# A change to a kernel

A Trainium2 kernel in Tile for eight cores. Each change is traced through the code before it is run; then its result is given, and at the end why.

## The inputs

From the reference program:

~~~python
kernel_name = 'mk_adaln_d1_jaxref_r4_26d60f'
~~~

The reference program's inputs, by name, type and shape, before any split over the cores:

~~~text
L0_attn_X: bfloat16 [2, 1024, 512]
L0_attn_W_in: bfloat16 [512, 1536]
L0_attn_b_in: bfloat16 [1536]
L0_attn_W_out: bfloat16 [512, 512]
L0_attn_b_out: bfloat16 [512]
L0_attn_gamma: bfloat16 [512]
L0_attn_beta: bfloat16 [512]
L0_ffn_gate_w: bfloat16 [512, 8]
L0_ffn_w_gate: bfloat16 [8, 512, 352]
L0_ffn_w_up: bfloat16 [8, 512, 352]
L0_ffn_w_down: bfloat16 [8, 352, 512]
L0_ffn_sw_gate: bfloat16 [512, 704]
L0_ffn_sw_up: bfloat16 [512, 704]
L0_ffn_sw_down: bfloat16 [704, 512]
L0_c: bfloat16 [2, 512]
L0_wmod: bfloat16 [512, 3072]
~~~

## The kernel

This version passes the check below.

~~~python
import numpy as np
import ml_dtypes
import concourse.bass as bass
from concourse import mybir
AF = mybir.ActivationFunctionType
ALU = mybir.AluOpType
F32 = mybir.dt.float32
BF = mybir.dt.bfloat16
U32 = mybir.dt.uint32
GROUPS = [list(range(8))]
def input_shard_spec():
    return {
        "L0_attn_X": ("core_a", ("core_b", "hbm"), None),
        "L0_c": ("core_a", None),
    }
def _core_table():
    tab = np.zeros((8, 128, 544), np.float32)
    inv = 1.0 / 10000.0 ** (np.arange(0, 256, 2, dtype=np.float32) / np.float32(256))
    for r in range(8):
        for t in range(2):
            pos = (r % 4) * 256 + t * 128 + np.arange(128, dtype=np.float32)
            ang = (pos[:, None] * inv[None, :]).astype(np.float32)
            tab[r, :, t * 128 : (t + 1) * 128] = np.cos(ang)
            tab[r, :, 256 + t * 128 : 256 + (t + 1) * 128] = np.sin(ang)
        b = r // 4
        tab[r, :, 512 + 16 * b : 512 + 16 * b + 16] = 1.0
    return tab.astype(ml_dtypes.bfloat16)
def _shared_table():
    tab = np.zeros((128, 512), np.float32)
    tab[:, 0:128] = np.eye(128)
    tab[:, 128:256] = np.triu(np.ones((128, 128)), 1)
    tab[:, 256:384] = 1.0
    tab[:, 384:512] = np.arange(128)[None, :]
    return tab.astype(ml_dtypes.bfloat16)
def kernel(tc, ins, outs):
    nc = tc.nc
    X, Win, b_in = ins["L0_attn_X"], ins["L0_attn_W_in"], ins["L0_attn_b_in"]
    Wout, b_out = ins["L0_attn_W_out"], ins["L0_attn_b_out"]
    gamma, beta = ins["L0_attn_gamma"], ins["L0_attn_beta"]
    c_in, wmod = ins["L0_c"], ins["L0_wmod"]
    out = outs[0]
    core_tab = nc.inline_tensor(_core_table(), name="core_tab")
    sh_tab = nc.inline_tensor(_shared_table(), name="sh_tab")
    def sync_after(later, earlier):
        tc.add_manual_dep(
            later.ins, earlier.ins.name,
            mybir.DependencyInfo(mybir.DependencyClass.Sync, mybir.DependencyReason.DATA),
            reason="loads behind the exchange",
        )
    with (
        tc.sbuf_pool(name="w", bufs=1) as wp,
        tc.psum_pool(name="ps", bufs=4) as pp,
        tc.psum_pool(name="kv", bufs=4) as kvp,
    ):
        def bank(dt=F32):
            return pp.tile([128, 512 if dt == F32 else 1024], dt, tag="ps", name="ps")
        def kbank():
            return kvp.tile([128, 512], F32, tag="kv", name="kv")
        engs = {mybir.EngineType.PE, mybir.EngineType.Activation, mybir.EngineType.DVE, mybir.EngineType.Pool, mybir.EngineType.SP}
        with tc.sbuf_pool(name="a", bufs=1) as ap, tc.sbuf_pool(name="r", bufs=2) as rp, tc.manual_schedule(engines=engs):
            warm = ap.tile([1, 2], F32, name="warm")
            nc.vector.memset(warm[:], 0.0)
            nc.scalar.activation(warm[:, 1:2], warm[:, 0:1], AF.Silu)
            aall = ap.tile([128, 8, 4], F32, name="aall")
            coll = tc.collective(replica_groups=GROUPS, shared_outs=[aall[:]], sems=1)
            cc = coll.__enter__()
            (recv,) = cc.sems
            x = ap.tile([128, 2, 512], BF, name="x")
            xv = X[0].rearrange("(t p) d -> p t d", p=128)
            cT = ap.tile([128, 4], BF, name="cT")
            nc.scalar.dma_start(out=cT[:], in_=c_in[0, :].rearrange("(p j) -> p j", j=4))
            for t in range(2):
                nc.sync.dma_start(out=x[:, t, :], in_=xv[:, t, :])
            sht = wp.tile([128, 512], BF, name="sht")
            nc.scalar.dma_start(out=sht[:], in_=sh_tab[:, :])
            gbr = ap.tile([8, 128], BF, name="gbr")
            nc.scalar.dma_start(out=gbr[0:4, :], in_=gamma[:].rearrange("(k p) -> k p", p=128))
            nc.scalar.dma_start(out=gbr[4:8, :], in_=beta[:].rearrange("(k p) -> k p", p=128))
            wms = [ap.tile([128, 4, n], BF, name=f"wm{i}") for i, n in enumerate((1024, 512, 1024, 512))]
            wmo = (0, 1024, 1536, 2560)
            def wmcol(i):
                g = (0, 0, 1, 2, 2, 3)[i]
                return wms[g], i * 512 - wmo[g]
            wmv = wmod[:, :].rearrange("(p j) n -> p j n", j=4)
            for j in range(2):
                nc.sync.dma_start(out=wms[0][:, 2 * j : 2 * j + 2, :], in_=wmv[:, 2 * j : 2 * j + 2, 0:1024])
            winq = ap.tile([128, 4, 512], BF, name="winq")
            win = [ap.tile([128, 1024], BF, name=f"win{k}") for k in range(4)]
            winv = Win[:, :].rearrange("(k p) n -> p k n", p=128)
            nc.sync.dma_start(out=win[0][:], in_=winv[:, 0, 512:1536])
            nc.sync.dma_start(out=wms[1][:], in_=wmv[:, :, 1024:1536])
            for k in range(1, 4):
                nc.sync.dma_start(out=win[k][:], in_=winv[:, k, 512:1536])
            pid = nc.sync.partition_id()
            tab = ap.tile([128, 544], BF, name="tab")
            nc.sync.dma_start(out=tab[:], in_=core_tab[bass.ds(pid, 1), :, :].rearrange("o p n -> p (o n)"))
            nc.sync.dma_start(out=winq[:], in_=winv[:, :, 0:512])
            wout = ap.tile([128, 4, 512], BF, name="wout")
            nc.sync.dma_start(out=wout[:, 0:2, :], in_=Wout[0:256, :].rearrange("(p k) n -> p k n", k=2))
            nc.sync.dma_start(out=wout[:, 2:4, :], in_=Wout[256:512, :].rearrange("(k p) n -> p k n", p=128))
            nc.sync.dma_start(out=wms[2][:], in_=wmv[:, :, 1536:2560])
            late = []
            swg = wp.tile([128, 4, 1408], BF, name="swg")
            nc.sync.dma_start(out=swg[:, :, 0:704], in_=ins["L0_ffn_sw_gate"][:, :].rearrange("(k p) n -> p k n", p=128))
            nc.sync.dma_start(out=swg[:, :, 704:1408], in_=ins["L0_ffn_sw_up"][:, :].rearrange("(k p) n -> p k n", p=128))
            swd = wp.tile([128, 6, 512], BF, name="swd")
            nc.sync.dma_start(out=swd[:, 0:5, :], in_=ins["L0_ffn_sw_down"][0:640, :].rearrange("(k p) n -> p k n", p=128))
            nc.sync.dma_start(out=swd[64:128, 5, :], in_=ins["L0_ffn_sw_down"][640:704, :])
            heat = ap.tile([128, 512], BF, name="heat")
            nc.vector.memset(heat[:], 0.0)
            nhalf = ap.tile([128, 2], F32, name="nhalf")
            nc.vector.memset(nhalf[:], -0.5)
            gbt = ap.tile([128, 4, 33], BF, name="gbt")
            nc.vector.memset(gbt[:], 0.0)
            inv512 = ap.tile([128, 1], BF, name="inv512")
            nc.vector.memset(inv512[:], 1.0 / 512)
            ms = ap.tile([128, 2, 33], BF, name="ms")
            nc.vector.memset(ms[:], 0.0)
            one4 = ap.tile([1, 132], BF, name="one4")
            nc.vector.memset(one4[:], 1.0)
            hot33 = ap.tile([1, 33], BF, name="hot33")
            nc.vector.memset(hot33[:], 0.0)
            nc.vector.memset(hot33[:, 32:33], 1.0)
            ef = ap.tile([128, 8], F32, name="ef")
            nc.vector.memset(ef[:], float(np.e))
            def heater(n):
                hot = bank()
                for _ in range(n):
                    nc.tensor.matmul(hot[:], heat[:, 0:128], heat[:], start=True, stop=True)
            heater(10)
            brow = ap.tile([1, 1536], BF, name="brow")
            nc.gpsimd.dma_start(out=brow[:], in_=b_in[:].rearrange("(o n) -> o n", o=1))
            bor = ap.tile([1, 512], BF, name="bor")
            nc.gpsimd.dma_start(out=bor[:], in_=b_out[:].rearrange("(o n) -> o n", o=1))
            gw = ap.tile([128, 4, 8], BF, name="gw")
            nc.gpsimd.dma_start(out=gw[:], in_=ins["L0_ffn_gate_w"][:, :].rearrange("(k p) e -> p k e", p=128))
            cos = tab[:, 0:256].rearrange("p (t n) -> p t n", t=2)
            sin = tab[:, 256:512].rearrange("p (t n) -> p t n", t=2)
            amask = tab[:, 512:544].rearrange("p (s c) -> p s c", s=8)
            idb = sht[:, 0:128]
            onesb = sht[:, 256:384]
            cs = ap.tile([128, 4], BF, name="cs")
            nc.scalar.activation(cs[:], cT[:], AF.Silu)
            csr = ap.tile([128, 4, 128], BF, name="csr")
            nc.scalar.copy(csr[:], cs[:].rearrange("p (j o) -> p j o", o=1).broadcast_to([128, 4, 128]))
            def bcast(ps, i, js):
                w, o = wmcol(i)
                for j in js:
                    nc.tensor.matmul(ps[:], csr[:, j, :], w[:, j, o : o + 512], start=j == 0, stop=j == 3)
                return ps
            def cols(ps, off, i, js, first, last):
                w, o = wmcol(i)
                for j in js:
                    for q in range(4):
                        nc.tensor.matmul(ps[:, off + q : off + q + 1], w[:, j, o + q * 128 : o + q * 128 + 128], cs[:, j : j + 1], start=first and j == 0 and q == 0, stop=last and j == 3 and q == 3)
            def plus_one(ps, off):
                nc.tensor.matmul(ps[:, off : off + 4], one4[:, 0:128], one4[:, 128:132], start=False, stop=False)
            def rstd(mv, name):
                v = ap.tile([128, 2], F32, name=name + "v")
                r = ap.tile([128, 2], F32, name=name + "r")
                nc.vector.tensor_scalar(v[:], mv[:, :, 1], 1e-5, None, op0=ALU.add)
                nc.gpsimd.tensor_tensor(r[:], v[:], nhalf[:], op=ALU.pow)
                return r
            def stats(src, name):
                mv = ap.tile([128, 2, 2], F32, name=name + "mv")
                st = rp.tile([128, 2, 6], F32, name="st")
                for t in range(2):
                    nc.vector.bn_stats(st[:, t, :], src[:, t, :])
                for t in range(2):
                    nc.vector.bn_aggr(mv[:, t, :], st[:, t, :])
                return mv, rstd(mv, name)
            mv1, r1 = stats(x, "s1")
            pgb = bank(BF)
            nc.tensor.transpose(pgb[:, 0:8], gbr[:], idb[0:8, 0:8])
            pcol = bank()
            cols(pcol, 4, 1, (0, 1), True, False)
            cols(pcol, 0, 0, (0, 1), False, False)
            plus_one(pcol, 4)
            pca, psa = kbank(), kbank()
            bcast(pca, 1, (0, 1))
            bcast(psa, 0, (0, 1))
            sb = [None, None]
            def sbstart(i):
                sb[i] = bank()
                nc.tensor.matmul(sb[i][0:33, :], hot33[:], brow[:, 512 + i * 512 : 1024 + i * 512], start=True, stop=False)
            sbstart(0)
            z = ap.tile([128, 2, 512], BF, name="z", tag="t2a")
            for t in range(2):
                nc.vector.tensor_scalar(z[:, t, :], x[:, t, :], mv1[:, t, 0:1], r1[:, t : t + 1], op0=ALU.subtract, op1=ALU.mult)
            g32 = ap.tile([128, 8], F32, name="g32")
            nc.vector.tensor_copy(g32[:], pgb[:, 0:8])
            nc.gpsimd.tensor_scalar(gbt[:, :, 0], g32[:, 0:4], -1.0, None, op0=ALU.mult)
            nc.gpsimd.tensor_copy(gbt[:, :, 32], g32[:, 4:8])
            nm1 = ap.tile([128, 2], F32, name="nm1")
            nc.vector.scalar_tensor_tensor(nm1[:], mv1[:, :, 0], -1.0, r1[:], op0=ALU.mult, op1=ALU.mult)
            hb = ap.tile([128, 2, 512], F32, name="hb", tag="t4a")
            for t in range(2):
                nc.scalar.activation(hb[:, t, :], x[:, t, :], AF.Identity, bias=nm1[:, t : t + 1], scale=r1[:, t : t + 1])
            pz = []
            for kk in range(2):
                p = bank(BF)
                for t in range(2):
                    for k2 in range(2):
                        k = kk * 2 + k2
                        nc.tensor.transpose(p[:, k2 * 256 + t * 128 : k2 * 256 + t * 128 + 128], z[:, t, k * 128 : k * 128 + 128], idb)
                pz.append(p)
            cols(pcol, 4, 1, (2, 3), False, False)
            cols(pcol, 0, 0, (2, 3), False, True)
            mc = ap.tile([128, 4, 4], F32, name="mc")
            pc2 = pcol[:, 0:8].rearrange("p (a k) -> p a k", a=2)
            nc.vector.tensor_tensor(mc[:, 2:4, :], pc2, g32[:, 0:4].rearrange("p (o k) -> p o k", o=1).broadcast_to([128, 2, 4]), op=ALU.mult)
            nc.vector.tensor_copy(mc[:, 0:2, :], pc2)
            bcast(pca, 1, (2, 3))
            bcast(psa, 0, (2,))
            nc.tensor.matmul(psa[:], one4[:, 0:128], bor[:], start=False, stop=False)
            bcast(psa, 0, (3,))
            hg = ap.tile([128, 4, 256], BF, name="hg", tag="t2d")
            hT = ap.tile([128, 4, 256], BF, name="hT", tag="t2c")
            ca1 = ap.tile([128, 512], F32, name="ca1")
            sab = ap.tile([128, 512], F32, name="sab")
            def hmake(dst, a, b, k):
                src = pz[k // 2][:, (k % 2) * 256 : (k % 2) * 256 + 256]
                if k < 2:
                    nc.scalar.activation(dst[:, k, :], src, AF.Identity, bias=mc[:, b, k : k + 1], scale=mc[:, a, k : k + 1])
                else:
                    nc.vector.tensor_scalar(dst[:, k, :], src, mc[:, a, k : k + 1], mc[:, b, k : k + 1], op0=ALU.mult, op1=ALU.add)
            for k in range(4):
                hmake(hg, 3, 2, k)
            for k in range(4):
                hmake(hT, 1, 0, k)
            nc.scalar.activation(ca1[:], pca[:], AF.Identity, bias=1.0)
            hsq = ap.tile([128, 4, 256], BF, name="hsq", tag="t2b")
            for k in (1, 0):
                nc.vector.tensor_tensor(hsq[:, 2 * k : 2 * k + 2, :], hT[:, 2 * k : 2 * k + 2, :], hT[:, 2 * k : 2 * k + 2, :], op=ALU.mult)
            nc.vector.tensor_copy(sab[:], psa[:])
            def hbmake(t):
                nc.gpsimd.tensor_tensor(hb[:, t, :], hb[:, t, :], ca1[:], op=ALU.mult)
                nc.gpsimd.tensor_tensor(hb[:, t, :], hb[:, t, :], sab[:], op=ALU.add)
            hbmake(0)
            kv = [[kbank() for _ in range(2)] for _ in range(2)]
            def split(ap2, i):
                return (
                    ap2[:, 512 * i : 512 * i + 256].rearrange("p (n e) -> p e n", e=2),
                    ap2[:, 512 * i + 256 : 512 * i + 512],
                )
            def sbrow(i, k):
                nc.tensor.matmul(sb[i][0:33, :], gbt[:, k, :], win[k][:, i * 512 : i * 512 + 512], start=False, stop=k == 3)
            def kvmm(k):
                for t in range(2):
                    for i in range(2):
                        for h, rhs in enumerate(split(win[k][:], i)):
                            nc.tensor.matmul(kv[t][i][:, h * 256 : h * 256 + 256], hg[:, k, t * 128 : t * 128 + 128], rhs, start=k == 0 and h == 0, stop=False)
            sbstart(1)
            sbrow(0, 0)
            sbrow(1, 0)
            kvmm(0)
            sbrow(0, 1)
            sbrow(1, 1)
            kvmm(1)
            psS = bank()
            for t in range(2):
                for m, src in ((0, hT), (1, hsq)):
                    for k2 in range(4):
                        nc.tensor.matmul(psS[:, 2 * m + t : 2 * m + t + 1], src[:, k2, t * 128 : t * 128 + 128], inv512[:], start=k2 == 0, stop=k2 == 3)
            s4 = ap.tile([128, 2, 2], F32, name="s4")
            nc.vector.tensor_copy(s4[:], psS[:, 0:4].rearrange("p (m t) -> p m t", m=2))
            msq = ap.tile([128, 2], F32, name="msq")
            nc.vector.tensor_tensor(msq[:], s4[:, 0, :], s4[:, 0, :], op=ALU.mult)
            var = ap.tile([128, 2], F32, name="var")
            nc.vector.scalar_tensor_tensor(var[:], s4[:, 1, :], 1e-5, msq[:], op0=ALU.add, op1=ALU.subtract)
            r2 = ap.tile([128, 2], F32, name="r2")
            nc.gpsimd.tensor_tensor(r2[:], var[:], nhalf[:], op=ALU.pow)
            nc.vector.tensor_copy(ms[:, :, 0], s4[:, 0, :])
            hbmake(1)
            sbrow(0, 2)
            sbrow(1, 2)
            kvmm(2)
            nc.vector.tensor_tensor(ms[:, :, 32], var[:], r2[:], op=ALU.mult)
            sbrow(0, 3)
            sbrow(1, 3)
            psM = bank()
            for t in range(2):
                nc.tensor.matmul(psM[0:33, t * 128 : t * 128 + 128], ms[:, t, :], idb, start=True, stop=True)
            mrows = ap.tile([33, 256], BF, name="mrows")
            nc.scalar.copy(mrows[:], psM[0:33, 0:256])
            kvmm(3)
            sbr = ap.tile([33, 1536], BF, name="sbr")
            nc.scalar.copy(sbr[:, 512:1024], sb[0][0:33, :])
            nc.vector.tensor_copy(sbr[:, 1024:1536], sb[1][0:33, :])
            for t in range(2):
                for i in (1, 0):
                    if t == 1 and i == 1:
                        pga = bank()
                        cols(pga, 0, 2, (0, 1, 2, 3), True, True)
                    for h, rhs in enumerate(split(sbr[:, :], 1 + i)):
                        nc.tensor.matmul(kv[t][i][:, h * 256 : h * 256 + 256], mrows[:, t * 128 : t * 128 + 128], rhs, start=False, stop=h == 1)
            base = ap.tile([128, 2, 512], F32, name="base")
            def basemake(t, eng):
                eng.tensor_tensor(base[:, t, :], hb[:, t, :], ga[:], op=ALU.mult)
                eng.tensor_tensor(base[:, t, :], base[:, t, :], x[:, t, :], op=ALU.add)
            sbq = bank()
            nc.tensor.matmul(sbq[0:33, :], hot33[:], brow[:, 0:512], start=True, stop=False)
            for k in range(4):
                nc.tensor.matmul(sbq[0:33, :], gbt[:, k, :], winq[:, k, :], start=False, stop=k == 3)
            qT = ap.tile([128, 4, 256], BF, name="qT")
            qsl = [slice(0, 256, 2), slice(1, 256, 2), slice(256, 384), slice(384, 512)]
            pqs = [bank(), bank()]
            for c in range(4):
                for k in range(4):
                    nc.tensor.matmul(pqs[c // 2][:, (c % 2) * 256 : (c % 2) * 256 + 256], winq[:, k, qsl[c]], hg[:, k, :], start=k == 0 and c % 2 == 0, stop=False)
            psA = bank()
            nrm = ap.tile([128, 2, 2], F32, name="nrm")
            Ps, P1s, ws = [], [], []
            for t in range(2):
                ks = ap.tile([128, 2, 512], BF, name=f"ks{t}")
                nc.scalar.copy(ks[:, 1, :], kv[t][1][:])
                nc.vector.tensor_copy(ks[:, 0, :], kv[t][0][:])
                if t == 0:
                    gcol = ap.tile([128, 4, 4], F32, name="gcol")
                    nc.scalar.activation(gcol[:, 0, :], pga[:, 0:4], AF.Copy, scale=2.0)
                    nc.scalar.activation(gcol[:, 2, :], pga[:, 0:4], AF.Abs, scale=2.0)
                    ghl = ap.tile([128, 2, 4], BF, name="ghl")
                    gd = ap.tile([128, 2, 4, 128], BF, name="gd")
                    nc.gpsimd.tensor_scalar(gcol[:, 1, :], gcol[:, 0, :], 0.0, -0.5, op0=ALU.is_ge, op1=ALU.add)
                    nc.gpsimd.tensor_scalar(gcol[:, 3, :], gcol[:, 2, :], 0.5, None, op0=ALU.max)
                    nc.gpsimd.tensor_tensor(gcol[:, 2, :], gcol[:, 3, :], gcol[:, 1, :], op=ALU.mult)
                    nc.gpsimd.tensor_copy(ghl[:, 0, :], gcol[:, 2, :])
                    nc.gpsimd.tensor_tensor(ghl[:, 1, :], gcol[:, 2, :], ghl[:, 0, :], op=ALU.subtract)
                for i in (1, 0):
                    junk = rp.tile([128, 512], BF, name="junk")
                    nc.scalar.activation(junk[:], ks[:, i, :], AF.Square, scale=2.0 if i == 0 else 1.0, accum_out=nrm[:, t, i : i + 1])
                U = rp.tile([128, 2, 128], BF, name="U")
                W = rp.tile([128, 2, 128], BF, name="W")
                P = ap.tile([128, 512], BF, name=f"P{t}")
                P1 = ap.tile([128, 128], BF, name=f"P1{t}")
                cb2 = cos[:, t : t + 1, :].broadcast_to([128, 2, 128])
                sb2 = sin[:, t : t + 1, :].broadcast_to([128, 2, 128])
                nc.vector.tensor_tensor(U[:], ks[:, :, 0:128], cb2, op=ALU.mult)
                nc.vector.tensor_tensor(W[:], ks[:, :, 128:256], sb2, op=ALU.mult)
                nc.vector.tensor_tensor(P[:], ks[:, 0, :], ks[:, 1, :], op=ALU.mult)
                nc.vector.tensor_tensor(U[:], U[:], W[:], op=ALU.subtract)
                nc.vector.tensor_tensor(P1[:], U[:, 0, :], U[:, 1, :], op=ALU.mult)
                pr = rp.tile([128, 1], F32, name="pr")
                nc.gpsimd.tensor_tensor(pr[:], nrm[:, t, 0:1], nrm[:, t, 1:2], op=ALU.mult)
                w = ap.tile([128, 2], BF, name=f"w{t}")
                nc.gpsimd.tensor_tensor(w[:, 0:1], pr[:], nhalf[:, 0:1], op=ALU.pow)
                nc.gpsimd.tensor_scalar(w[:, 1:2], w[:, 0:1], -1.0, None, op0=ALU.mult)
                if t == 0:
                    for a in range(2):
                        nc.gpsimd.tensor_tensor(
                            gd[:, a, :, :],
                            ghl[:, a, :].rearrange("p (k o) -> p k o", o=1).broadcast_to([128, 4, 128]),
                            idb.rearrange("p (o n) -> p o n", o=1).broadcast_to([128, 4, 128]),
                            op=ALU.mult,
                        )
                if t == 1:
                    pgr = bank()
                    for a in range(2):
                        nc.tensor.matmul(pgr[:], onesb, gd[:, a, :, :].rearrange("p k n -> p (k n)"), start=a == 0, stop=a == 1)
                acc_terms = [
                    (0, P1[:], w[:, 0:1]), (1, P[:, 0:128], w[:, 0:1]), (1, P[:, 128:256], w[:, 0:1]),
                    (2, P[:, 256:384], w[:, 0:1]), (3, P[:, 384:512], w[:, 0:1]), (1, P1[:], w[:, 1:2]),
                ]
                for i, (c, l, r) in enumerate(acc_terms):
                    nc.tensor.matmul(psA[:, c : c + 1], l, r, start=t == 0 and i == 0, stop=t == 1 and i == 5)
            nc.scalar.copy(sbr[:, 0:512], sbq[0:33, :])
            gah = ap.tile([128, 512], BF, name="gah")
            nc.scalar.copy(gah[:], pgr[:])
            ga = ap.tile([128, 512], F32, name="ga")
            nc.scalar.copy(ga[:], pgr[:])
            for c in range(4):
                nc.tensor.matmul(pqs[c // 2][:, (c % 2) * 256 : (c % 2) * 256 + 256], sbr[:, qsl[c]], mrows[:], start=False, stop=c % 2 == 1)
            amine = ap.tile([128, 4], F32, name="amine")
            acopy = nc.vector.tensor_scalar(amine[:], psA[:, 0:4], 0.125, None, op0=ALU.add)
            cc.remote_dma_broadcast_einops(aall[:], amine[:], remote_sem=recv, repeat="R p f -> S p R f")
            cc.wait_inc(recv, 16, acquire=[aall[:]])
            coll.__exit__(None, None, None)
            woutg = ap.tile([128, 4, 512], BF, name="woutg")
            def woutmake(c):
                nc.vector.tensor_tensor(woutg[:, c, :], wout[:, c, :], gah[:], op=ALU.mult)
            basemake(1, nc.gpsimd)
            for i in range(2):
                nc.scalar.copy(qT[:, i * 2 : i * 2 + 2, :], pqs[i][:].rearrange("p (a n) -> p a n", a=2))
            wgu, wdn = [], []
            for e in range(8):
                g = wp.tile([128, 4, 704], BF, name=f"wgu{e}")
                d = wp.tile([128, 3, 512], BF, name=f"wdn{e}")
                late.append(nc.sync.dma_start(out=g[:, :, 0:352], in_=ins["L0_ffn_w_gate"][e].rearrange("(k p) n -> p k n", p=128)))
                if e == 0:
                    sync_after(late[0], acopy)
                nc.sync.dma_start(out=g[:, :, 352:704], in_=ins["L0_ffn_w_up"][e].rearrange("(k p) n -> p k n", p=128))
                nc.sync.dma_start(out=d[:, 0:2, :], in_=ins["L0_ffn_w_down"][e, 0:256, :].rearrange("(k p) n -> p k n", p=128))
                nc.sync.dma_start(out=d[32:128, 2, :], in_=ins["L0_ffn_w_down"][e, 256:352, :])
                wgu.append(g)
                wdn.append(d)
                if e == 0:
                    nc.sync.dma_start(out=wms[3][:], in_=wmv[:, :, 2560:3072])
            pcol2 = bank()
            cols(pcol2, 4, 4, (0, 1, 2, 3), True, False)
            plus_one(pcol2, 4)
            cols(pcol2, 0, 3, (0, 1, 2, 3), False, True)
            mc2 = ap.tile([128, 2, 4], F32, name="mc2")
            nc.scalar.copy(mc2[:], pcol2[:, 0:8].rearrange("p (a k) -> p a k", a=2))
            gw32 = ap.tile([128, 4, 8], F32, name="gw32")
            nc.gpsimd.tensor_tensor(gw32[:], gw[:], mc2[:, 1, :].rearrange("p (k o) -> p k o", o=1).broadcast_to([128, 4, 8]), op=ALU.mult)
            gwhl = ap.tile([128, 4, 16], BF, name="gwhl")
            nc.gpsimd.tensor_copy(gwhl[:, :, 0:8], gw32[:])
            nc.gpsimd.tensor_tensor(gwhl[:, :, 8:16], gw32[:], gwhl[:, :, 0:8], op=ALU.subtract)
            sbb = ap.tile([128, 4, 128], BF, name="sbb")
            nc.gpsimd.tensor_copy(sbb[:], mc2[:, 0, :].rearrange("p (k o) -> p k o", o=1).broadcast_to([128, 4, 128]))
            heater(2)
            nc.gpsimd.memset(swd[0:64, 5, :], 0.0)
            for e in range(8):
                nc.gpsimd.memset(wdn[e][0:32, 2, :], 0.0)
            for c in range(4):
                woutmake(c)
            am = ap.tile([128, 8, 4], F32, name="am")
            nc.vector.tensor_tensor(am[:], aall[:], amask, op=ALU.mult)
            A = ap.tile([128, 4], F32, name="A")
            nc.vector.tensor_reduce(A[:], am[:].rearrange("p s c -> p c s"), axis=mybir.AxisListType.X, op=ALU.add)
            qa = ap.tile([128, 4, 256], BF, name="qa")
            for c in range(4):
                if c == 2:
                    nc.scalar.activation(qa[:, c, :], qT[:, c, :], AF.Copy, scale=A[:, c : c + 1])
                else:
                    nc.vector.tensor_scalar(qa[:, c, :], qT[:, c, :], A[:, c : c + 1], None, op0=ALU.mult)
            basemake(0, nc.vector)
            x2 = wp.tile([128, 2, 512], F32, name="x2")
            mv3 = ap.tile([128, 2, 2], F32, name="mv3")
            st3 = ap.tile([128, 2, 6], F32, name="st3")
            pys = []
            for t in range(2):
                py = bank()
                for c in range(4):
                    nc.tensor.matmul(py[:], qa[:, c, t * 128 : t * 128 + 128], woutg[:, c, :], start=c == 0, stop=c == 3)
                pys.append(py)
            jx = ap.tile([128, 512], BF, name="jx")
            e3 = ap.tile([128, 2], F32, name="e3")
            for t in range(2):
                nc.vector.scalar_tensor_tensor(x2[:, t, :], pys[t][:], r2[:, t : t + 1], base[:, t, :], op0=ALU.mult, op1=ALU.add)
            nc.scalar.activation(jx[:], x2[:, 0, :], AF.Identity, scale=1.0 / 512, accum_out=mv3[:, 0, 0:1])
            nc.scalar.activation(jx[:], x2[:, 0, :], AF.Square, scale=float(512**-0.5), accum_out=e3[:, 0:1])
            nc.vector.bn_stats(st3[:, 1, :], x2[:, 1, :])
            nc.vector.tensor_tensor(e3[:, 1:2], mv3[:, 0, 0:1], mv3[:, 0, 0:1], op=ALU.mult)
            nc.vector.bn_aggr(mv3[:, 1, :], st3[:, 1, :])
            nc.vector.tensor_tensor(mv3[:, 0, 1:2], e3[:, 0:1], e3[:, 1:2], op=ALU.subtract)
            heater(12)
            r3 = rstd(mv3, "s3")
            nmr = ap.tile([128, 2], F32, name="nmr")
            nc.vector.scalar_tensor_tensor(nmr[:], mv3[:, :, 0], -1.0, r3[:], op0=ALU.mult, op1=ALU.mult)
            z32 = ap.tile([128, 2, 512], F32, name="z32", tag="t4a")
            zh = ap.tile([128, 2, 512], BF, name="zh", tag="t2a")
            zl = ap.tile([128, 2, 512], BF, name="zl", tag="t2b")
            for t in range(2):
                nc.vector.tensor_scalar(zh[:, t, :], x2[:, t, :], mv3[:, t, 0:1], r3[:, t : t + 1], op0=ALU.subtract, op1=ALU.mult)
            zhT = ap.tile([128, 4, 256], BF, name="zhT", tag="t2c")
            zlT = ap.tile([128, 4, 256], BF, name="zlT", tag="t2d")
            h2T = wp.tile([128, 4, 256], BF, name="h2T")
            def transp(src):
                ps2 = [bank(BF), bank(BF)]
                for t in range(2):
                    for k in range(4):
                        o = (k % 2) * 256 + t * 128
                        nc.tensor.transpose(ps2[k // 2][:, o : o + 128], src[:, t, k * 128 : k * 128 + 128], idb)
                return ps2
            pzh = transp(zh)
            for k in range(4):
                src = pzh[k // 2][:, (k % 2) * 256 : (k % 2) * 256 + 256]
                if k < 2:
                    nc.scalar.activation(h2T[:, k, :], src, AF.Identity, bias=mc2[:, 0, k : k + 1], scale=mc2[:, 1, k : k + 1])
                else:
                    nc.vector.tensor_scalar(h2T[:, k, :], src, mc2[:, 1, k : k + 1], mc2[:, 0, k : k + 1], op0=ALU.mult, op1=ALU.add)
            for t in range(2):
                nc.scalar.activation(z32[:, t, :], x2[:, t, :], AF.Identity, bias=nmr[:, t : t + 1], scale=r3[:, t : t + 1])
            nc.scalar.copy(zhT[:, 0:2, :], pzh[0][:, 0:512].rearrange("p (k n) -> p k n", k=2))
            nc.vector.tensor_copy(zhT[:, 2:4, :], pzh[1][:, 0:512].rearrange("p (k n) -> p k n", k=2))
            for t in range(2):
                nc.vector.tensor_tensor(zl[:, t, :], z32[:, t, :], zh[:, t, :], op=ALU.subtract)
            pzl = transp(zl)
            nc.scalar.copy(zlT[:, 0:2, :], pzl[0][:, 0:512].rearrange("p (k n) -> p k n", k=2))
            nc.vector.tensor_copy(zlT[:, 2:4, :], pzl[1][:, 0:512].rearrange("p (k n) -> p k n", k=2))
            iota8 = sht[:, 384:392]
            comb = wp.tile([128, 2, 8], F32, name="comb")
            for t in range(2):
                pl = bank()
                for k in range(4):
                    nc.tensor.matmul(pl[:, 0:8], sbb[:, k, :], gw[:, k, :], start=k == 0, stop=False)
                for k in range(4):
                    nc.tensor.matmul(pl[:, 0:8], zhT[:, k, t * 128 : t * 128 + 128], gwhl[:, k, 0:8], start=False, stop=False)
                    nc.tensor.matmul(pl[:, 0:8], zhT[:, k, t * 128 : t * 128 + 128], gwhl[:, k, 8:16], start=False, stop=False)
                    nc.tensor.matmul(pl[:, 0:8], zlT[:, k, t * 128 : t * 128 + 128], gwhl[:, k, 0:8], start=False, stop=k == 3)
                lg = rp.tile([128, 8], F32, name="lg")
                nc.vector.tensor_copy(lg[:], pl[:, 0:8])
                mx = rp.tile([128, 8], F32, name="mx")
                nc.vector.max(mx[:], lg[:])
                ix = rp.tile([128, 8], U32, name="ix")
                nc.vector.max_index(ix[:], mx[:], lg[:])
                ixf = rp.tile([128, 2], F32, name="ixf")
                nc.vector.tensor_copy(ixf[:], ix[:, 0:2])
                dl = rp.tile([128, 8], F32, name="dl")
                nc.vector.tensor_scalar(dl[:], mx[:], mx[:, 0:1], None, op0=ALU.subtract)
                ex = rp.tile([128, 8], F32, name="ex")
                nc.gpsimd.tensor_tensor(ex[:], ef[:], dl[:], op=ALU.pow)
                sm = rp.tile([128, 1], F32, name="sm")
                nc.vector.tensor_reduce(sm[:], ex[:], axis=mybir.AxisListType.X, op=ALU.add)
                rs = rp.tile([128, 1], F32, name="rs")
                nc.vector.reciprocal(rs[:], sm[:])
                tw = rp.tile([128, 2], F32, name="tw")
                nc.vector.tensor_scalar(tw[:], ex[:, 0:2], rs[:], None, op0=ALU.mult)
                o1 = rp.tile([128, 8], F32, name="o1")
                o2 = rp.tile([128, 8], F32, name="o2")
                nc.vector.tensor_scalar(o1[:], iota8, ixf[:, 0:1], tw[:, 0:1], op0=ALU.is_equal, op1=ALU.mult)
                nc.vector.tensor_scalar(o2[:], iota8, ixf[:, 1:2], tw[:, 1:2], op0=ALU.is_equal, op1=ALU.mult)
                nc.vector.tensor_tensor(comb[:, t, :], o1[:], o2[:], op=ALU.add)
            pgv = bcast(bank(), 5, range(4))
            gs = rp.tile([128, 512], F32, name="gs", tag="tmp")
            gm = rp.tile([128, 512], F32, name="gm", tag="tmp")
            gbv = wp.tile([128, 512], F32, name="gbv")
            nc.vector.tensor_scalar(gs[:], pgv[:], 0.0, -0.5, op0=ALU.is_ge, op1=ALU.add)
            nc.scalar.activation(gm[:], pgv[:], AF.Abs, scale=2.0)
            nc.vector.scalar_tensor_tensor(gbv[:], gm[:], 0.5, gs[:], op0=ALU.max, op1=ALU.mult)
        with tc.sbuf_pool(name="m", bufs=1) as ap, tc.sbuf_pool(name="mr", bufs=2) as rp:
            acc = ap.tile([128, 2, 512], F32, name="acc")
            def ffn(wg, goff, uoff, starts, wd, first, e):
                gt = rp.tile([128, 6, 256], BF, name="gt")
                for i, s in enumerate(starts):
                    pg = bank()
                    for k in range(4):
                        nc.tensor.matmul(pg[:, 0:256], wg[:, k, goff + s : goff + s + 128], h2T[:, k, :], start=k == 0, stop=k == 3)
                    for k in range(4):
                        nc.tensor.matmul(pg[:, 256:512], wg[:, k, uoff + s : uoff + s + 128], h2T[:, k, :], start=k == 0, stop=k == 3)
                    sg = rp.tile([128, 256], BF, name="sg")
                    nc.scalar.activation(sg[:], pg[:, 0:256], AF.Silu)
                    nc.vector.tensor_tensor(gt[:, i, :], sg[:], pg[:, 256:512], op=ALU.mult)
                n = len(starts)
                for t in range(2):
                    po = kbank()[:]
                    for i in range(n):
                        nc.tensor.matmul(po, gt[:, i, t * 128 : t * 128 + 128], wd[:, i, :], start=i == 0, stop=i == n - 1)
                    if first:
                        nc.scalar.copy(acc[:, t, :], po)
                    else:
                        nc.vector.scalar_tensor_tensor(acc[:, t, :], po, comb[:, t, e : e + 1], acc[:, t, :], op0=ALU.mult, op1=ALU.add)
            ffn(swg, 0, 704, [0, 128, 256, 384, 512, 576], swd, True, 0)
            for e in range(8):
                ffn(wgu[e], 0, 352, [0, 128, 224], wdn[e], False, e)
            fin = ap.tile([128, 2, 512], BF, name="fin")
            for t in range(2):
                tmp = rp.tile([128, 512], F32, name="tmp")
                nc.vector.tensor_tensor(tmp[:], acc[:, t, :], gbv[:], op=ALU.mult)
                nc.vector.tensor_tensor(fin[:, t, :], tmp[:], x2[:, t, :], op=ALU.add)
            gath = ap.tile([128, 8, 1024], BF, name="gath")
            with tc.collective(replica_groups=GROUPS, shared_outs=[gath[:]], sems=1) as cc:
                (recv,) = cc.sems
                inc = cc.remote_dma_broadcast_einops(gath[:], fin[:].rearrange("p t d -> p (t d)"), remote_sem=recv, repeat="R p f -> S p R f")
                cc.wait_inc(recv, inc, acquire=[gath[:]])
            nc.sync.dma_start(
                out=out[:, :, :].rearrange("b s d -> (b s) d").rearrange("(r t p) d -> p r t d", r=8, t=2),
                in_=gath[:].rearrange("p r (t d) -> p r t d", t=2),
            )
~~~

## The check

Each version is built for the chip and then run in the instruction-level simulator with its race detector on. The run must end, and the outputs must be finite and agree with the reference within bounds. A version can fail by a data race, a semaphore race, a deadlock, NaN or inf, wrong values, a read of memory that it has not written, or a refusal by the build. The simulator fills memory that was never written with NaN and refuses most reads of bytes that still belong to an earlier tile. Tile gives a tile its slot at its first write; tiles of one tag take their slots in the order in which the code first writes them, while other ready work may be reordered; a deadlock over slots is found when the kernel is built.

## Change 1, to the kernel above

~~~diff
--- before.py
+++ after.py
@@ -102,7 +102,9 @@
             late = []
             swg = wp.tile([128, 4, 1408], BF, name="swg")
             nc.sync.dma_start(out=swg[:, :, 0:704], in_=ins["L0_ffn_sw_gate"][:, :].rearrange("(k p) n -> p k n", p=128))
-            nc.sync.dma_start(out=swg[:, :, 704:1408], in_=ins["L0_ffn_sw_up"][:, :].rearrange("(k p) n -> p k n", p=128))
+            swu = ins["L0_ffn_sw_up"][:, :].rearrange("(k p) n -> p k n", p=128)
+            nc.sync.dma_start(out=swg[:, :, 768:1408], in_=swu[:, :, 0:640])
+            nc.sync.dma_start(out=swg[:, :, 704:768], in_=swu[:, :, 640:704])
             swd = wp.tile([128, 6, 512], BF, name="swd")
             nc.sync.dma_start(out=swd[:, 0:5, :], in_=ins["L0_ffn_sw_down"][0:640, :].rearrange("(k p) n -> p k n", p=128))
             nc.sync.dma_start(out=swd[64:128, 5, :], in_=ins["L0_ffn_sw_down"][640:704, :])
@@ -170,8 +172,6 @@
                     nc.vector.bn_aggr(mv[:, t, :], st[:, t, :])
                 return mv, rstd(mv, name)
             mv1, r1 = stats(x, "s1")
-            pgb = bank(BF)
-            nc.tensor.transpose(pgb[:, 0:8], gbr[:], idb[0:8, 0:8])
             pcol = bank()
             cols(pcol, 4, 1, (0, 1), True, False)
             cols(pcol, 0, 0, (0, 1), False, False)
@@ -187,10 +187,6 @@
             z = ap.tile([128, 2, 512], BF, name="z", tag="t2a")
             for t in range(2):
                 nc.vector.tensor_scalar(z[:, t, :], x[:, t, :], mv1[:, t, 0:1], r1[:, t : t + 1], op0=ALU.subtract, op1=ALU.mult)
-            g32 = ap.tile([128, 8], F32, name="g32")
-            nc.vector.tensor_copy(g32[:], pgb[:, 0:8])
-            nc.gpsimd.tensor_scalar(gbt[:, :, 0], g32[:, 0:4], -1.0, None, op0=ALU.mult)
-            nc.gpsimd.tensor_copy(gbt[:, :, 32], g32[:, 4:8])
             nm1 = ap.tile([128, 2], F32, name="nm1")
             nc.vector.scalar_tensor_tensor(nm1[:], mv1[:, :, 0], -1.0, r1[:], op0=ALU.mult, op1=ALU.mult)
             hb = ap.tile([128, 2, 512], F32, name="hb", tag="t4a")
@@ -204,8 +200,14 @@
                         k = kk * 2 + k2
                         nc.tensor.transpose(p[:, k2 * 256 + t * 128 : k2 * 256 + t * 128 + 128], z[:, t, k * 128 : k * 128 + 128], idb)
                 pz.append(p)
+            pgb = kvp.tile([128, 1024], BF, tag="kv", name="kv")
+            nc.tensor.transpose(pgb[:, 0:8], gbr[:], idb[0:8, 0:8])
             cols(pcol, 4, 1, (2, 3), False, False)
             cols(pcol, 0, 0, (2, 3), False, True)
+            g32 = ap.tile([128, 8], F32, name="g32")
+            nc.vector.tensor_copy(g32[:], pgb[:, 0:8])
+            nc.gpsimd.tensor_scalar(gbt[:, :, 0], g32[:, 0:4], -1.0, None, op0=ALU.mult)
+            nc.gpsimd.tensor_copy(gbt[:, :, 32], g32[:, 4:8])
             mc = ap.tile([128, 4, 4], F32, name="mc")
             pc2 = pcol[:, 0:8].rearrange("p (a k) -> p a k", a=2)
             nc.vector.tensor_tensor(mc[:, 2:4, :], pc2, g32[:, 0:4].rearrange("p (o k) -> p o k", o=1).broadcast_to([128, 2, 4]), op=ALU.mult)
@@ -345,18 +347,15 @@
                 w = ap.tile([128, 2], BF, name=f"w{t}")
                 nc.gpsimd.tensor_tensor(w[:, 0:1], pr[:], nhalf[:, 0:1], op=ALU.pow)
                 nc.gpsimd.tensor_scalar(w[:, 1:2], w[:, 0:1], -1.0, None, op0=ALU.mult)
-                if t == 0:
-                    for a in range(2):
-                        nc.gpsimd.tensor_tensor(
-                            gd[:, a, :, :],
-                            ghl[:, a, :].rearrange("p (k o) -> p k o", o=1).broadcast_to([128, 4, 128]),
-                            idb.rearrange("p (o n) -> p o n", o=1).broadcast_to([128, 4, 128]),
-                            op=ALU.mult,
-                        )
+                nc.gpsimd.tensor_tensor(
+                    gd[:, t, :, :],
+                    ghl[:, t, :].rearrange("p (k o) -> p k o", o=1).broadcast_to([128, 4, 128]),
+                    idb.rearrange("p (o n) -> p o n", o=1).broadcast_to([128, 4, 128]),
+                    op=ALU.mult,
+                )
                 if t == 1:
-                    pgr = bank()
-                    for a in range(2):
-                        nc.tensor.matmul(pgr[:], onesb, gd[:, a, :, :].rearrange("p k n -> p (k n)"), start=a == 0, stop=a == 1)
+                    pgh = bank()
+                    nc.tensor.matmul(pgh[:], onesb, gd[:, 0, :, :].rearrange("p k n -> p (k n)"), start=True, stop=True)
                 acc_terms = [
                     (0, P1[:], w[:, 0:1]), (1, P[:, 0:128], w[:, 0:1]), (1, P[:, 128:256], w[:, 0:1]),
                     (2, P[:, 256:384], w[:, 0:1]), (3, P[:, 384:512], w[:, 0:1]), (1, P1[:], w[:, 1:2]),
@@ -365,13 +364,16 @@
                     nc.tensor.matmul(psA[:, c : c + 1], l, r, start=t == 0 and i == 0, stop=t == 1 and i == 5)
             nc.scalar.copy(sbr[:, 0:512], sbq[0:33, :])
             gah = ap.tile([128, 512], BF, name="gah")
-            nc.scalar.copy(gah[:], pgr[:])
-            ga = ap.tile([128, 512], F32, name="ga")
-            nc.scalar.copy(ga[:], pgr[:])
+            nc.scalar.copy(gah[:], pgh[:])
+            pgr = bank()
+            for a in range(2):
+                nc.tensor.matmul(pgr[:], onesb, gd[:, a, :, :].rearrange("p k n -> p (k n)"), start=a == 0, stop=a == 1)
             for c in range(4):
                 nc.tensor.matmul(pqs[c // 2][:, (c % 2) * 256 : (c % 2) * 256 + 256], sbr[:, qsl[c]], mrows[:], start=False, stop=c % 2 == 1)
             amine = ap.tile([128, 4], F32, name="amine")
             acopy = nc.vector.tensor_scalar(amine[:], psA[:, 0:4], 0.125, None, op0=ALU.add)
+            ga = ap.tile([128, 512], F32, name="ga")
+            nc.scalar.copy(ga[:], pgr[:])
             cc.remote_dma_broadcast_einops(aall[:], amine[:], remote_sem=recv, repeat="R p f -> S p R f")
             cc.wait_inc(recv, 16, acquire=[aall[:]])
             coll.__exit__(None, None, None)
@@ -381,20 +383,19 @@
             basemake(1, nc.gpsimd)
             for i in range(2):
                 nc.scalar.copy(qT[:, i * 2 : i * 2 + 2, :], pqs[i][:].rearrange("p (a n) -> p a n", a=2))
-            wgu, wdn = [], []
-            for e in range(8):
-                g = wp.tile([128, 4, 704], BF, name=f"wgu{e}")
-                d = wp.tile([128, 3, 512], BF, name=f"wdn{e}")
-                late.append(nc.sync.dma_start(out=g[:, :, 0:352], in_=ins["L0_ffn_w_gate"][e].rearrange("(k p) n -> p k n", p=128)))
-                if e == 0:
+            wg = [wp.tile([128, 4, 1408], BF, name=f"wg{i}") for i in range(2)]
+            wu = [wp.tile([128, 4, 1408], BF, name=f"wu{i}") for i in range(2)]
+            wd = [wp.tile([128, 11, 512], BF, name=f"wd{i}") for i in range(2)]
+            wdv = ins["L0_ffn_w_down"][:, :, :].rearrange("e h d -> (e h) d").rearrange("(k p) n -> p k n", p=128)
+            for i in range(2):
+                for e in range(4):
+                    for dst, src in ((wg[i], "L0_ffn_w_gate"), (wu[i], "L0_ffn_w_up")):
+                        late.append(nc.sync.dma_start(out=dst[:, :, e * 352 : e * 352 + 352], in_=ins[src][i * 4 + e].rearrange("(k p) n -> p k n", p=128)))
+                if i == 0:
                     sync_after(late[0], acopy)
-                nc.sync.dma_start(out=g[:, :, 352:704], in_=ins["L0_ffn_w_up"][e].rearrange("(k p) n -> p k n", p=128))
-                nc.sync.dma_start(out=d[:, 0:2, :], in_=ins["L0_ffn_w_down"][e, 0:256, :].rearrange("(k p) n -> p k n", p=128))
-                nc.sync.dma_start(out=d[32:128, 2, :], in_=ins["L0_ffn_w_down"][e, 256:352, :])
-                wgu.append(g)
-                wdn.append(d)
-                if e == 0:
                     nc.sync.dma_start(out=wms[3][:], in_=wmv[:, :, 2560:3072])
+            for i in range(2):
+                nc.sync.dma_start(out=wd[i][:], in_=wdv[:, i * 11 : i * 11 + 11, :])
             pcol2 = bank()
             cols(pcol2, 4, 4, (0, 1, 2, 3), True, False)
             plus_one(pcol2, 4)
@@ -410,8 +411,6 @@
             nc.gpsimd.tensor_copy(sbb[:], mc2[:, 0, :].rearrange("p (k o) -> p k o", o=1).broadcast_to([128, 4, 128]))
             heater(2)
             nc.gpsimd.memset(swd[0:64, 5, :], 0.0)
-            for e in range(8):
-                nc.gpsimd.memset(wdn[e][0:32, 2, :], 0.0)
             for c in range(4):
                 woutmake(c)
             am = ap.tile([128, 8, 4], F32, name="am")
@@ -480,7 +479,7 @@
             nc.scalar.copy(zlT[:, 0:2, :], pzl[0][:, 0:512].rearrange("p (k n) -> p k n", k=2))
             nc.vector.tensor_copy(zlT[:, 2:4, :], pzl[1][:, 0:512].rearrange("p (k n) -> p k n", k=2))
             iota8 = sht[:, 384:392]
-            comb = wp.tile([128, 2, 8], F32, name="comb")
+            comb = wp.tile([128, 2, 8], BF, name="comb")
             for t in range(2):
                 pl = bank()
                 for k in range(4):
@@ -519,42 +518,74 @@
             nc.vector.tensor_scalar(gs[:], pgv[:], 0.0, -0.5, op0=ALU.is_ge, op1=ALU.add)
             nc.scalar.activation(gm[:], pgv[:], AF.Abs, scale=2.0)
             nc.vector.scalar_tensor_tensor(gbv[:], gm[:], 0.5, gs[:], op0=ALU.max, op1=ALU.mult)
-        with tc.sbuf_pool(name="m", bufs=1) as ap, tc.sbuf_pool(name="mr", bufs=2) as rp:
-            acc = ap.tile([128, 2, 512], F32, name="acc")
-            def ffn(wg, goff, uoff, starts, wd, first, e):
-                gt = rp.tile([128, 6, 256], BF, name="gt")
-                for i, s in enumerate(starts):
+        with tc.sbuf_pool(name="m", bufs=1) as ap, tc.sbuf_pool(name="mr", bufs=3) as rp:
+            gts = ap.tile([128, 6, 256], BF, name="gts")
+            nc.gpsimd.memset(gts[0:64, 5, :], 0.0)
+            def half(ps, w, off):
+                for k in range(4):
+                    nc.tensor.matmul(ps, w[:, k, off : off + 128], h2T[:, k, :], start=k == 0, stop=k == 3)
+            for j in range(5):
+                pg = bank()
+                half(pg[:, 0:256], swg, j * 128)
+                half(pg[:, 256:512], swg, 768 + j * 128)
+                sg = rp.tile([128, 256], BF, name="sg")
+                nc.scalar.activation(sg[:], pg[:, 0:256], AF.Silu)
+                nc.vector.tensor_tensor(gts[:, j, :], sg[:], pg[:, 256:512], op=ALU.mult)
+            pg = bank()
+            half(pg[:, 0:256], swg, 640)
+            sg = rp.tile([128, 256], BF, name="sg")
+            nc.scalar.activation(sg[64:128, :], pg[0:64, 0:256], AF.Silu)
+            nc.vector.tensor_tensor(gts[64:128, 5, :], sg[64:128, :], pg[64:128, 0:256], op=ALU.mult)
+            combr = ap.tile([128, 2, 8, 128], BF, name="combr")
+            for t in range(2):
+                nc.gpsimd.tensor_copy(combr[:, t, :, :], comb[:, t, :].rearrange("p (e o) -> p e o", o=1).broadcast_to([128, 8, 128]))
+            cmb = ap.tile([128, 8, 256], BF, name="cmb")
+            for e2 in range(4):
+                pb = bank()
+                for e in range(2):
+                    for t in range(2):
+                        o = e * 256 + t * 128
+                        nc.tensor.matmul(pb[:, o : o + 128], combr[:, t, e2 * 2 + e, :], idb, start=True, stop=True)
+                nc.scalar.copy(cmb[:, e2 * 2 : e2 * 2 + 2, :], pb[:].rearrange("p (e n) -> p e n", e=2))
+            cmx = ap.tile([128, 2, 3, 256], BF, name="cmx")
+            for i in range(2):
+                for q in range(3):
+                    nc.gpsimd.tensor_copy(cmx[:, i, q, :], cmb[:, i * 4 + q + 1, :])
+                    nc.gpsimd.tensor_copy(cmx[0 : 96 - 32 * q, i, q, :], cmb[0 : 96 - 32 * q, i * 4 + q, :])
+            gte = [ap.tile([128, 11, 256], BF, name=f"gte{i}") for i in range(2)]
+            for i in range(2):
+                for j in range(11):
                     pg = bank()
-                    for k in range(4):
-                        nc.tensor.matmul(pg[:, 0:256], wg[:, k, goff + s : goff + s + 128], h2T[:, k, :], start=k == 0, stop=k == 3)
-                    for k in range(4):
-                        nc.tensor.matmul(pg[:, 256:512], wg[:, k, uoff + s : uoff + s + 128], h2T[:, k, :], start=k == 0, stop=k == 3)
+                    half(pg[:, 0:256], wg[i], j * 128)
+                    half(pg[:, 256:512], wu[i], j * 128)
                     sg = rp.tile([128, 256], BF, name="sg")
                     nc.scalar.activation(sg[:], pg[:, 0:256], AF.Silu)
-                    nc.vector.tensor_tensor(gt[:, i, :], sg[:], pg[:, 256:512], op=ALU.mult)
-                n = len(starts)
-                for t in range(2):
-                    po = kbank()[:]
-                    for i in range(n):
-                        nc.tensor.matmul(po, gt[:, i, t * 128 : t * 128 + 128], wd[:, i, :], start=i == 0, stop=i == n - 1)
-                    if first:
-                        nc.scalar.copy(acc[:, t, :], po)
-                    else:
-                        nc.vector.scalar_tensor_tensor(acc[:, t, :], po, comb[:, t, e : e + 1], acc[:, t, :], op0=ALU.mult, op1=ALU.add)
-            ffn(swg, 0, 704, [0, 128, 256, 384, 512, 576], swd, True, 0)
-            for e in range(8):
-                ffn(wgu[e], 0, 352, [0, 128, 224], wdn[e], False, e)
+                    gu = rp.tile([128, 256], BF, name="gu")
+                    nc.vector.tensor_tensor(gu[:], sg[:], pg[:, 256:512], op=ALU.mult)
+                    cw = cmx[:, i, j // 3, :] if j in (2, 5, 8) else cmb[:, i * 4 + (j * 128) // 352, :]
+                    nc.vector.tensor_tensor(gte[i][:, j, :], gu[:], cw, op=ALU.mult)
             fin = ap.tile([128, 2, 512], BF, name="fin")
-            for t in range(2):
-                tmp = rp.tile([128, 512], F32, name="tmp")
-                nc.vector.tensor_tensor(tmp[:], acc[:, t, :], gbv[:], op=ALU.mult)
-                nc.vector.tensor_tensor(fin[:, t, :], tmp[:], x2[:, t, :], op=ALU.add)
-            gath = ap.tile([128, 8, 1024], BF, name="gath")
-            with tc.collective(replica_groups=GROUPS, shared_outs=[gath[:]], sems=1) as cc:
-                (recv,) = cc.sems
-                inc = cc.remote_dma_broadcast_einops(gath[:], fin[:].rearrange("p t d -> p (t d)"), remote_sem=recv, repeat="R p f -> S p R f")
-                cc.wait_inc(recv, inc, acquire=[gath[:]])
-            nc.sync.dma_start(
-                out=out[:, :, :].rearrange("b s d -> (b s) d").rearrange("(r t p) d -> p r t d", r=8, t=2),
-                in_=gath[:].rearrange("p r (t d) -> p r t d", t=2),
-            )
+            pieces = [(0, 0, 512), (1, 0, 256), (1, 256, 512)]
+            gaths = [ap.tile([128, 8, c1 - c0], BF, name=f"gath{t}{c0}") for t, c0, c1 in pieces]
+            ov = out[:, :, :].rearrange("b s d -> (b s) d").rearrange("(r t p) d -> t p r d", r=8, t=2)
+            with tc.collective(replica_groups=GROUPS, shared_outs=[g[:] for g in gaths], sems=3) as cc:
+                def send(n):
+                    t, c0, c1 = pieces[n]
+                    cc.remote_dma_broadcast_einops(gaths[n][:], fin[:, t, c0:c1], remote_sem=cc.sems[n], repeat="R p f -> S p R f")
+                def recv(n):
+                    t, c0, c1 = pieces[n]
+                    cc.wait_inc(cc.sems[n], 16, acquire=[gaths[n][:]])
+                    nc.sync.dma_start(out=ov[t, :, :, c0:c1], in_=gaths[n][:])
+                for n, (t, c0, c1) in enumerate(pieces):
+                    po = kbank()[:, 0 : c1 - c0]
+                    terms = [(gts, swd, j) for j in range(6)] + [(gte[i], wd[i], j) for i in range(2) for j in range(11)]
+                    for m, (g, d, j) in enumerate(terms):
+                        nc.tensor.matmul(po, g[:, j, t * 128 : t * 128 + 128], d[:, j, c0:c1], start=m == 0, stop=m == 27)
+                    tmp = rp.tile([128, 512], F32, name="tmp")
+                    nc.vector.tensor_tensor(tmp[:, c0:c1], po, gbv[:, c0:c1], op=ALU.mult)
+                    nc.vector.tensor_tensor(fin[:, t, c0:c1], tmp[:, c0:c1], x2[:, t, c0:c1], op=ALU.add)
+                    send(n)
+                    if n == 1:
+                        recv(0)
+                recv(1)
+                recv(2)
~~~

### Trace

1. The hunks, in the diff's order.
 - swg load: up columns 0:640 go to 768:1408, up 640:704 to 704:768.
 - pgb leaves the "ps" tag for "kv", and its transpose moves behind the pz transposes. g32 and the gbt writes move with it.
 - gd is built one half per t. pgh (hi half) is a new "ps" tile, and pgr and ga move later.
 - Expert weights become wg, wu and wd, two tiles each. The wdn memsets go. comb becomes BF.
 - The FFN phase is rewritten: gts, combr, cmb, cmx and gte, then three pieces, each with its own gather tile and semaphore.

2. Shared weights. `half(pg[:, 0:256], swg, 640)` reads columns 640..767, which are gate 640..703 on output partitions 0-63 and up 640..703 on 64-127. The other chunks read gate at j*128 and up at 768+j*128, j=0..4, ending at 1408. All 1408 columns are loaded. Question: do the hidden rows meet the right down rows? `gts[64:128, 5, :]` meets `swd[64:128, 5, :]`, which is down 640:704. Rows 0-63 are memset in both gts and swd. This matches.

3. Legality of the tail. `nc.scalar.activation(sg[64:128, :], pg[0:64, 0:256], AF.Silu)` reads PSUM from partition 0 and writes SBUF from 64. Both starts are quadrant starts with 64 lanes. The Trainium skill's VectorE page models input and output start quadrants as separate quantities; for ScalarE it states no rule against a shift. The following product reads sg and pg both at 64, one from SBUF and one from PSUM. Only the written half of sg is read.

4. "kv" slots. First writes in order, before the FFN phase: pca, psa, pgb, kv[0][0], kv[0][1], kv[1][0], kv[1][1], seven tiles on four slots. The last three need pgb, pca and psa back. Their readers are the g32 copy (DVE), `nc.scalar.activation(ca1[:], pca[:]...)` (ACT) and `nc.vector.tensor_copy(sab[:], psa[:])` (DVE). Does any of these wait on kvmm? g32 needs the pgb transpose, ca1 follows the hmakes, and sab follows hsq, which needs hT. None reads a kv tile. There is no cycle.

5. Order around pgb. PE runs z transposes, pgb, then pcol's second half. DVE runs z, nm1, g32, then mc. The z transposes need z, which DVE issues before g32. gbt is memset early and filled by Pool after g32; its first use is sbrow(0, 0), later. The mc line reads g32 after its new place. pgb is 1024 BF elements, 2048 bytes, the same bank size, and the 8-column bf16 transpose has an even count at unit step. The bank's later kv tile opens with `start=k == 0 and h == 0`, which clears the bits, and h=1 then overwrites clear columns.

6. "ps" slots, first part. Order: hot, pcol, sb0, pz0, pz1, sb1, psS, psM, pga, sbq, pqs0, pqs1, psA, pgh, pgr, pcol2. pz1 needs hot's slot, and hot has only PE writers. sb1 needs pcol (mc copies), psS a pz (hmakes). At sbq and both pqs, pga still lives, which makes four. psA at t=0 takes pga's slot after the two gcol activations, which ACT issues without waiting on psA.

7. "ps" slots at t=1. Live: sbq, pqs0, pqs1, psA. pgh needs sbq back, released by `nc.scalar.copy(sbr[:, 0:512], sbq[0:33, :])`, later in the text. ACT before that copy has the ks[t=1] copy of kv[1][1] and the Squares, which need kv results that PE produced before pgh. So the copy runs while PE waits at pgh. Next ACT does gah, which needs pgh only.
 PE then does acc_terms(t=1) and pgr. pgr takes pgh's slot (after gah) or psA's (after acopy). Neither reader needs pgr. acc_terms needs w from Pool, and Pool's chain needs nrm from ACT, already issued. No cycle.

8. Who writes gd? gd[:, 0] at t=0 and gd[:, 1] at t=1, both from ghl written at t=0. pgh reads only gd[:, 0]; pgr follows both. Question: does gah keep its value from the hi half alone? ghl[:, 0] is the bf16 rounding of the gate, so hi equals bf16(hi+lo) apart from a possible last-bit tie. That closes. ga is assigned before `basemake(1, nc.gpsimd)`, where the closure reads the name.

9. Expert loads. wg[i] columns e*352..e*352+351 for e=0..3 fill 1408. `sync_after(late[0], acopy)` still names the first gate load of i=0; the rest stand behind it on the SP queue. acopy does not wait on any of these loads. wms[3] is loaded before its use in bcast 5. wdv has 8*352=2816=22*128 rows, so wd[i] takes k-rows i*11..i*11+10. No row is left unwritten, so the removed memsets have no reader.

10. Space. The weights were 8*(5632+3072)=69632 bytes per partition and are now 6*11264=67584, so phase one shrinks. Phase two: gts 3072, combr 4096, cmb 4096, cmx 3072, gte 11264, fin 2048, gathers 16384, plus three each of sg, gu (512) and tmp (2048), 9216. About 53 KB over about 94 KB for w. This fits.

11. Routing weights. `matmul(pb[:, o : o + 128], combr[:, t, e2 * 2 + e, :], idb)` gives out[m, n] = comb[n, e], the token weight on every partition. Four such products at offsets 0, 128, 256 and 384 each use start=True; clearing bits leaves the data, and none accumulates.
 Straddling chunks: j=2 covers 256..383 with boundary 352, so 96 rows of expert 0; j=5 covers 640..767, boundary 704, 64 rows of expert 1; j=8 covers 1024..1151, boundary 1056, 32 rows of expert 2. `0 : 96 - 32 * q` gives 96, 64, 32. Other j: 0,1→0; 3,4→1; 6,7→2; 9,10→3 by (j*128)//352. Correct.
 All cmx writes are Pool copies in SBUF. The partial overwrite follows a full write on the same partitions, and Tile tracks the dependence.

12. comb and gte add bf16 roundings of about 0.4% on the expert term only, before the gate and the x2 sum. Expert choice is still made from F32 logits, so no route flips. This is small.

13. Sums. terms has 6+22=28 entries, with start at m=0 and stop at m=27. Widths are 512, 256, 256, within one bank. Each piece computes po*gbv + x2, the former result with comb already inside gte.

14. Gather. `ov[t, :, :, c0:c1]` maps token r*256+t*128+p, as before, and the three pieces cover disjoint columns or t. Semaphores: each piece has its own. Could a send wait on a peer's later send? The order on every core is send 0, send 1, recv 0, send 2, recv 1, recv 2, so each wait follows its own send. A hoisted recv(0) is held if the send counts as a writer of gaths[0], which is the builder's matter and not printed.
 The constant 16 replaces `inc`. The first exchange, same eight cores and same einops pattern, waits for 16, and its count would have to be size-independent. The printed lines do not show a size dependence.

15. Weighing. No cycle in either PSUM tag, no unwritten read, and index maps that agree with the weights. The riskiest new access is the peers' write into the three gather tiles, closed by `cc.wait_inc(cc.sems[n], 16, acquire=[gaths[n][:]])` on a semaphore per piece; the literal 16 and the partition-shifted Silu are the residual doubt. The version is expected to pass.

Verdict before the run: it passes the check (chance of passing: 83 in 100).

### Result

The version passed the check.

## Why change 1 passed

A near version deadlocked:

~~~text
concourse.bass_interp.DeadlockException: Deadlock detected!
Tile ps_251 (needed by I-252, InstMatmult from kernel.py::202) is waiting for a slot of tag 'ps' (without tag= or offset=, a tile's tag is its name) of pool 'ps' (bufs=4); all of that tag's slots are held by ps_207, ps_231, ps_241, ps_246.
If the tiles on a line above must be live at the same time, raise bufs= for their tag or give some of them another tag.
Core 0, ins I-253, InstMatmult from kernel.py::155 deadlocked waiting for instruction I-252, InstMatmult from kernel.py::202 to start in instruction I-253
[cut]
~~~

From that version to this one (the hunks that bear on the fault; 5 others are left out):

~~~diff
--- before.py
+++ after.py
@@ -199,5 +201,5 @@
                         nc.tensor.transpose(p[:, k2 * 256 + t * 128 : k2 * 256 + t * 128 + 128], z[:, t, k * 128 : k * 128 + 128], idb)
                 pz.append(p)
-            pgb = bank(BF)
+            pgb = kvp.tile([128, 1024], BF, tag="kv", name="kv")
             nc.tensor.transpose(pgb[:, 0:8], gbr[:], idb[0:8, 0:8])
             cols(pcol, 4, 1, (2, 3), False, False)
~~~

The riskiest spot is the moved transpose. In text order, PE's "ps" tiles are hot, pcol, sb[0], pz0, pz1. Hot has no reader, so pz1 takes its slot; pcol, sb[0], pz0 and pz1 then fill `bufs=4`.

None can be freed before pgb is read. pcol needs its second `cols` and the mc lines, of which the product reads g32. The pz tiles are read by `hmake`, which needs mc. sb[0] is copied only after sbrow, which PE reaches later. g32 itself reads pgb.

`pgb = kvp.tile([128, 1024], BF, tag="kv", name="kv")` avoids this: only pca and psa precede it among four "kv" slots.

The near version wrote `pgb = bank(BF)` at that place. Its message says that ps_251, needed by I-252 from line 202, waits on tag 'ps', whose slots four tiles hold. Counted from the hunk's header, line 202 of the near version is the transpose into pgb, so ps_251 is pgb. Five "ps" tiles are first written before it and only hot can be freed, so the holders are the four named above. I-253, the `cols` matmul that follows in the text, waits behind I-252. The limit of four slots is the code's `bufs=4`, and the message repeats it. The kernel before the change was safe because pgb was written and copied to g32 before pz1 needed a slot.

The trace in hindsight. The forecast was right. Steps 4 and 5 decide it: pgb is the third "kv" tile and its reader g32 waits on no kv result; step 6's "ps" list is right without pgb. The trace never asked what pgb in "ps" would do, and step 15 ranked the gather tiles riskiest instead.

Step 14 left the literal 16 open and guessed about a hoisted recv(0). By the tools' rule a push adds 2 per sender, so eight senders give 16 whatever the size, and `wait_inc` only declares the count: the reads of `gaths[n]` wait, no engine is held. The pass settles in the simulator the partition-shifted Silu of step 3 and the precision of step 12; on the chip, not run.

To carry over. When a PSUM tile's first write is moved later on PE, list the tiles its tag holds at that point and, if they fill the tag's slots, check that some holder's last reader does not depend on the moved tile or on later PE work.
